# A change to a kernel

A Trainium2 kernel in raw Bass. Each change is traced through the code before it is run; then its result is given, and at the end why.

## The inputs

From the reference program:

~~~python
kernel_name = 'mk_vit_tower_cls_d1_tok_img768_r4_f83ebf'
~~~

The reference program's inputs, by name, type and shape:

~~~text
x: float32 [16, 3, 128, 128]
cls_tok: float32 [1, 1, 192]
L0_tok_W: float32 [192, 768]
L0_tok_b: float32 [192]
L0_attn_qkv_w: float32 [192, 576]
L0_attn_qkv_b: float32 [576]
L0_attn_proj_w: float32 [192, 192]
L0_attn_proj_b: float32 [192]
L0_ffn_Wg: float32 [192, 8]
L0_ffn_bg: float32 [8]
L0_ffn_W1: float32 [8, 192, 768]
L0_ffn_b1: float32 [8, 768]
L0_ffn_W2: float32 [8, 768, 192]
L0_ffn_b2: float32 [8, 192]
~~~

## The kernel

This version passes the check below. Parts that the changes do not touch are left out, as marked.

~~~python
import concourse.bass as bass
from concourse import mybir
from contextlib import ExitStack
F32 = mybir.dt.float32
U32 = mybir.dt.uint32
I32 = mybir.dt.int32
BF16 = mybir.dt.bfloat16
ALU = mybir.AluOpType
ACT = mybir.ActivationFunctionType
AX = mybir.AxisListType
B = 16
C_IN, IMG, PATCH = 3, 128, 16
NPATCH = (IMG // PATCH) ** 2
N = NPATCH + 1
D = 192
DH_, DL_ = 128, D - 128
KT = PATCH * PATCH * C_IN // 128
H, DH = 12, 16
HH = H // 2
CH = HH * DH
VA = DH + 1
XW = N + VA
PAIRS = B // 2
ITERS = 6
E, HID = 8, 768
MT = HID // 128
TILES = PAIRS + 1
NTOK = B * N
ROWS = 128
TOPK = 2
SLOTS = 128
ST = (TOPK * NTOK + E * (SLOTS - 1)) // SLOTS
G = TOPK * TILES
# ... lines 34 to 36 left out
EPS = 1e-5
# ... lines 38 to 40 left out
class Area:
    def __init__(self, tensor):
        self.tensor, self.used = tensor, 0
    def take(self, n):
        self.used += n
        return self.tensor[:, self.used - n:self.used]
    def again(self):
        self.used = 0
def build(nc, xp, cls_tok, tok_w, tok_b, qkv_w, qk_b, v_b, proj_w, proj_b, wg, bg, w1, b1, w2, b2, out):
    ctx = ExitStack()
    with ctx:
        def sb(name, shape, dt=F32):
            return ctx.enter_context(nc.sbuf_tensor(name, shape, dt))
        def sem(name):
            return ctx.enter_context(nc.semaphore(name))
        tokw = sb("tokw", [128, KT, D])
        tokb = sb("tokb", [128, D])
# ... lines 58 to 65 left out
        wg_h = sb("wg_h", [DH_, E])
        wg_l = sb("wg_l", [DL_, E])
        bgb = sb("bgb", [128, E])
        ident = sb("ident", [128, 128])
        ones = sb("ones", [1, N])
        mask = sb("mask", [CH, HH])
        hid = sb("hid", [128, TILES, D])
# ... lines 73 to 80 stand in the diff
        xT_l = sb("xT_l", [DL_, 2, N])
        qT = [front.take(4 * N).rearrange("p (f m n) -> p f m n", f=2, m=2) for s in range(2)]
        kT = [front.take(4 * N)[0:CH].rearrange("p (f m n) -> p f m n", f=2, m=2) for s in range(2)]
        spare = sb("spare", [128, 4 * HH * N])
        kbd = [t.rearrange("p (f m h n) -> p f m h n", f=2, m=2, h=HH) for t in (front.take(4 * HH * N), spare[:, :])]
# ... lines 86 to 91 left out
        wall = sb("wall", [ROWS, B * H, VA])
        csum = sb("csum", [N, B * H])
        mx2 = sb("mx2", [N, 2])
        grow = sb("grow", [1, 4])
# ... lines 96 to 101 stand in the diff
        V = [spare[0:N, HH * N * c:HH * N * (c + 1)].rearrange("p (h n) -> p h n", n=N) for c in range(4)]
        Fin = [area.take(HH * N).rearrange("p (h n) -> p h n", n=N) for c in range(4)]
        den = sb("den", [N, 2, H])
        rden = sb("rden", [N, 2, H])
        ctxv = sb("ctxv", [N, 2, D])
        cT_h = sb("cT_h", [DH_, 2, NPATCH])
# ... lines 108 to 119 stand in the diff
        ysum = area.take(D)
        yout = [area.take(D) for p in range(2)]
# ... lines 122 to 129 stand in the diff
        topf = sb("topf", [128, TILES, TOPK])
        gk = sb("gk", [128, 4, TILES])
        chosen = sb("chosen", [128, TOPK, TILES, E])
# ... lines 133 to 167 left out
        token_of = sb("token_of", [128, 2, TOPK, TILES], BF16)
        npad_row = sb("npad_row", [128, 1])
        tri_e = sb("tri_e", [128, E, E])
        before = sb("before", [128, 128])
        before_b = sb("before_b", [128, 128], BF16)
        ones_b = sb("ones_b", [128, 128], BF16)
        w1h = big[:, 0:E * HID].rearrange("p (e n) -> p e n", e=E)
        w1l = big[0:DL_ + 1, E * HID:2 * E * HID].rearrange("p (e n) -> p e n", e=E)
        w2a = sb("w2a", [128, E, MT * D])
        x2_rows = nc.dram_tensor("x2_rows", (NTOK, D), F32).ap()
        sums = nc.dram_tensor("sums", (NTOK + SLOTS, D), F32).ap()
        sx = [ctx.enter_context(nc.psum_tensor(f"sx{m}", [128, 2, 512], F32)) for m in range(2)]
        bank = [ctx.enter_context(nc.psum_tensor(f"bank{b}", [128, 512], F32)) for b in range(4)]
        half_heads = [sx[m][0:N, :, 0:HH * N].rearrange("p b (h n) -> p b h n", n=N) for m in range(2)]
        gram = [sx[m][0:N, :, 0:HH * XW].rearrange("p b (h n) -> p b h n", n=XW) for m in range(2)]
        HP, HTP = sx
        XP, YP = bank[0], bank[1:3]
        P = [sx[c // 2][0:N, c % 2, 0:HH * N] for c in range(4)]
# ... lines 186 to 196 stand in the diff
            sem(n) for n in ("emb_done", "emb_free", "stat_ok", "mv_ok"))
        eps_ok, sqrt_ok, rstd_ok = (sem(n) for n in ("eps_ok", "sqrt_ok", "rstd_ok"))
        xncls_ok, clsT_done, clsT_ok, xn_ok, xnT_done, xT_ok = (
            sem(n) for n in ("xncls_ok", "clsT_done", "clsT_ok", "xn_ok", "xnT_done", "xT_ok"))
        qk_done, v_done, q_ok, k_ok, kbd_ok, vx_ok = (
            sem(n) for n in ("qk_done", "v_done", "q_ok", "k_ok", "kbd_ok", "vx_ok"))
# ... lines 203 to 209 left out
        t_ok, p1_done, qs_ok, sm_ok, v_ok, p2_done, fin_ok = (
            sems(n, 4) for n in ("t_ok", "p1_done", "qs_ok", "sm_ok", "v_ok", "p2_done", "fin_ok"))
        hb_ok, wv_done, den_ok, rden_ok, ctx_ok, ctxT_done, cT_ok, proj_done, h2_ok, stat2_ok, mv2_ok = (
            sem(n) for n in ("hb_ok", "wv_done", "den_ok", "rden_ok", "ctx_ok", "ctxT_done", "cT_ok", "proj_done",
                             "h2_ok", "stat2_ok", "mv2_ok"))
        eps2_ok, sqrt2_ok, rstd2_ok, x2_ok, x2T_done, x2T_ok = (
            sem(n) for n in ("eps2_ok", "sqrt2_ok", "rstd2_ok", "x2_ok", "x2T_done", "x2T_ok"))
        logit_done, logit_ok, top_ok, topi_ok, topf_ok, gdiff_ok, gexp_ok = (
            sem(n) for n in ("logit_done", "logit_ok", "top_ok", "topi_ok", "topf_ok", "gdiff_ok", "gexp_ok"))
        token_ok, inp_idx_ok, b2_in, ysum_ok, gsplit_ok, found_ok = (
            sem(n) for n in ("token_ok", "inp_idx_ok", "b2_in", "ysum_ok", "gsplit_ok", "found_ok"))
        chosen_ok, count_ok, total_done, rank_done = (
            sem(n) for n in ("chosen_ok", "count_ok", "total_done",
                             "rank_done"))
        sge_ok, in_j_ok, slot_p_ok, in_p_ok, val_ok = (
# ... lines 225 to 232 stand in the diff
            sem(n) for n in ("xe_done", "xe_ok", "l1_done", "h_ok", "hT_done", "hT_ok", "l2_done", "y_ok"))
        block = ctx.enter_context(nc.Block())
# ... lines 235 to 240 stand in the diff
            return [(dram[(2 * t + m) * N + 1:(2 * t + m + 1) * N, :], slice(m * NPATCH, (m + 1) * NPATCH))
                    for m in range(2)]
# ... lines 243 to 272 stand in the diff
        @block.gpsimd
        def _(pool):
            pool.memset(ident[:, :], 0.0).then_inc(ident_zero, 1)
            pool.memset(mask[:, :], 1.0).then_inc(mask_one, 1)
            pool.memset(tri_e[:, :, :], 1.0).then_inc(tri_ok, 1)
            pool.memset(before[:, :], 1.0).then_inc(before_ok, 1)
# ... lines 279 to 281 left out
            for m in range(2):
                pool.wait_ge(eidx_ok, 5 + m)
                pool.iota(i_img[m * NPATCH:(m + 1) * NPATCH, 0:PAIRS], pattern=[[2, PAIRS]], base=m,
                          channel_multiplier=0).then_inc(eidx_ok, 1)
            pool.wait_ge(eidx_ok, 7)
            pool.iota(i_img[:, PAIRS:TILES], pattern=[[0, 1]], base=0, channel_multiplier=1).then_inc(eidx_ok, 1)
            for m in range(2):
                pool.wait_ge(eidx_ok, 8 + m)
                pool.iota(i_tok[m * NPATCH:(m + 1) * NPATCH], pattern=[[0, 1]], base=1,
# ... lines 291 to 298 stand in the diff
            pool.wait_ge(mask_one, 1)
            pool.affine_select(out=mask[:, :], in_=mask[:, :], compare_op=ALU.is_ge, fill=0.0, base=0,
                               pattern=[[-DH, HH]], channel_multiplier=1).then_inc(mask_half, 1)
# ... lines 302 to 306 left out
                               pattern=[[1, E], [-1, E]], channel_multiplier=0).then_inc(tri_ok, 1)
            pool.wait_ge(before_ok, 1)
            pool.affine_select(out=before[:, :], in_=before[:, :], compare_op=ALU.is_ge, fill=0.0, base=-1,
# ... lines 310 to 315 stand in the diff
                    pool.tensor_tensor(
                        kbd[s][0:CH, f], kT[s][:, f].unsqueeze(2).broadcast_to([CH, 2, HH, N]),
                        mask[:, :].unsqueeze(1).unsqueeze(3).broadcast_to([CH, 2, HH, N]), ALU.mult,
# ... lines 319 to 335 left out
            def gather(j):
                if j >= XINS:
                    pool.wait_ge(xe_done, j - XINS + 1)
                pool.indirect_dma_start(out=xin[j % XINS], out_offset=None, in_=x2_rows,
# ... lines 340 to 349 stand in the diff
                    pool.wait_ge(add_out, 16 * j)
                pool.indirect_dma_start(out=sums, out_offset=bass.IndirectOffsetOnAxis(ap=idx_add[:, j:j + 1], axis=0),
                                        in_=yout[j % 2], in_offset=None, compute_op=ALU.add).then_inc(add_out, 16)
# ... lines 353 to 355 left out
        def _(act):
            for dst, src in ((tokb[:, :], tok_b.partition_broadcast(128)),
                             (wqkv_h[:, :], qkv_w[0:DH_, :]), (wqkv_l[:, :], qkv_w[DH_:D, :]),
                             (qkb[:, :], qk_b), (vb[:, :], v_b.partition_broadcast(128)),
                             (wp_h[:, :], proj_w[0:DH_, :]), (wp_l[:, :], proj_w[DH_:D, :]),
                             (pb[:, :], proj_b.partition_broadcast(128)),
                             (wg_h[:, :], wg[0:DH_, :]), (wg_l[:, :], wg[DH_:D, :]),
# ... lines 363 to 370 stand in the diff
            act.wait_ge(clsT_done, 1)
            for k, (dst, rows) in enumerate(((xT_h, DH_), (xT_l, DL_))):
                act.copy(dst[:, :, NPATCH], bank[0][0:rows, k * 16:k * 16 + 2]).then_inc(clsT_ok, 1)
# ... lines 374 to 405 left out
            def attention(i, s, first, more):
                if more:
                    transposed_x(i + 1)
                if not first:
                    transpose_out(i - 1, 1)
                exponential(i, 0)
                if more:
                    qk_out(i + 1, 1 - s)
                if not first:
                    gram_out(i - 1, 1)
                transpose_out(i, 0)
                gram_out(i, 0)
# ... lines 418 to 423 stand in the diff
                attention(2 * ii + 2, 0, False, True)
            attention(PAIRS - 1, 1, False, False)
            transpose_out(PAIRS - 1, 1)
            gram_out(PAIRS - 1, 1)
            def square_out(g):
                for c in range(4):
                    act.wait_ge(p1_done[c], g + 1)
                    act.mul(Qs[c][0:N, :, :].rearrange("p h n -> p (h n)"), P[c], BETA).then_inc(qs_ok[c], 1)
            def context_out(j):
                act.wait_ge(ctxT_done, j + 1)
                for k, (dst, dstc, rows) in enumerate(((cT_h, cTc_h, DH_), (cT_l, cTc_l, DL_))):
                    settled(act)
# ... lines 436 to 456 stand in the diff
                act.wait_ge(xe_done, j + 1)
                if not isinstance(j, int) or j:
                    act.wait_ge(l1_done, j)
                act.copy(xe_h, XP[:, 0:SLOTS]).then_inc(xe_ok, 1)
                act.copy(xe_l[0:DL_], XP[0:DL_, SLOTS:2 * SLOTS]).then_inc(xe_ok, 1)
# ... lines 462 to 473 left out
            hidden_out(ST - 1)
        @block.vector
        def _(dve):
            dve.memset(ones[:, :], 1.0).then_inc(ones_ok, 1)
            dve.memset(mv[:, :, :], 1.0).then_inc(mv_init, 1)
# ... lines 479 to 508 stand in the diff
                    rows = 128 if t < PAIRS else B
                    dve.bn_aggr(dst[0:rows, t, :], stats[0:rows, t, :]).then_inc(mv_sem, 1)
                dve.wait_ge(mv_sem, TILES)
            with dve.Fori(0, PAIRS // 2) as it:
# ... lines 513 to 526 left out
            dve.tensor_scalar(xncls[:, :], hid[0:B, PAIRS, :], mv[0:B, PAIRS, 0:1], rstd[0:B, PAIRS:TILES],
                              ALU.subtract, ALU.mult).then_inc(xncls_ok, 1)
            def normalise(i):
                if not isinstance(i, int) or i:
                    dve.wait_ge(xnT_done, i)
                dve.tensor_scalar(xn[:, :], hid[:, i, :], mv[:, i, 0:1], rstd[:, i:i + 1] if isinstance(i, int) else
# ... lines 533 to 538 stand in the diff
                                  AX.X, ALU.max).then_inc(rmax_ok, 1)
                dve.wait_ge(rmax_ok, 2 * i + m + 1)
# ... lines 541 to 552 left out
            def column_sums(i, m):
                dve.wait_ge(xtv_ok, 2 * i + m + 1)
                settled(dve)
                dve.tensor_reduce(csum[:, bass.ds((2 * i + m) * H, H)], xtv[m][0:N, :, 0:N],
                                  AX.X, ALU.add).then_inc(csum_ok, 1)
            def attention(i, first, norm):
                maximum(i, 0)
                values(i, 0)
                if not first:
# ... lines 562 to 571 stand in the diff
            attention(PAIRS - 2, False, False)
            attention(PAIRS - 1, False, False)
            column_sums(PAIRS - 1, 1)
            dve.wait_ge(csum_ok, B)
# ... lines 576 to 596 left out
            def middle(g, c):
                dve.wait_ge(qs_ok[c], g + 1)
                dve.scalar_tensor_tensor(Sm[c][0:N, :, :].rearrange("p h n -> p (h n)"),
                                         T[c][0:N, :, :].rearrange("p h n -> p (h n)"), 28.0 * KAPPA, P[c],
                                         ALU.mult, ALU.add).then_inc(sm_ok[c], 1)
            def close(g, c, dst, done):
                dve.wait_ge(p2_done[c], g + 1)
                dve.wait_ge(v_ok[c], g + 1)
                dve.scalar_tensor_tensor(dst[c][0:N, :, :].rearrange("p h n -> p (h n)"),
                                         V[c][:, :, :].rearrange("p h n -> p (h n)"), CV, P[c],
                                         ALU.mult, ALU.add).then_inc(done[c], 1)
            def context(j):
                dve.wait_ge(wv_done, j + 1)
                prod = bank[0][0:N, 0:2 * H * VA].rearrange("p (g v) -> p g v", v=VA)
                dve.tensor_scalar(den[:, :, :].rearrange("p m h -> p (m h)"), prod[:, :, VA - 1],
                                  -0.25 / KAPPA, 1e-8, ALU.mult, ALU.max).then_inc(den_ok, 1)
                dve.wait_ge(den_ok, j + 1)
                dve.reciprocal(rden[:, :, :], den[:, :, :]).then_inc(rden_ok, 1)
                dve.wait_ge(rden_ok, j + 1)
                dve.scalar_tensor_tensor(
# ... lines 617 to 653 stand in the diff
            with dve.Fori(1, PAIRS - 1) as j:
# ... lines 655 to 683 stand in the diff
            dve.tensor_copy(topf[:, :, :], topi[:, :, 0:TOPK]).then_inc(topf_ok, 1)
            dve.wait_ge(topf_ok, 1)
            dve.wait_ge(gexp_ok, 1)
            dve.tensor_scalar(gk[:, 0, :], gk[:, 1, :], 1.0, None, ALU.add).then_inc(gate_step, 1)
# ... lines 688 to 802 left out
        def _(pe):
            def two(dst, st_h, st_l, mv_h, mv_l):
# ... lines 805 to 818 stand in the diff
            pe.transpose(bank[0][:, 0:B], xncls[:, 0:DH_], ident[0:B, 0:B])
            pe.transpose(bank[0][0:DL_, B:2 * B], xncls[:, DH_:D], ident[0:B, 0:B]).then_inc(clsT_done, 1)
            pe.wait_ge(clsT_ok, 2)
            def transpose_x(i):
                pe.wait_ge(xn_ok, i + 1)
                if not isinstance(i, int) or i:
                    pe.wait_ge(xT_ok, 2 * i)
                    pe.wait_ge(k_ok, 2 * i)
                pe.transpose(bank[0][:, 0:128], xn[:, 0:DH_], ident[:, :])
                pe.transpose(bank[0][0:DL_, 128:256], xn[:, DH_:D], ident[:, :]).then_inc(xnT_done, 1)
# ... lines 829 to 843 left out
            def scores(i, s, m):
# ... lines 845 to 850 left out
                for f in range(2):
                    last = pe.matmul(sx[m][0:N, f, 0:HH * N], qT[s][:, f, m, :],
                                     kbd[s][:, f, m, :, :].rearrange("p h n -> p (h n)"), start=True, stop=True)
                last.then_inc(score_done, 1)
            def transposes(i, m):
                pe.wait_ge(exp_ok, 2 * i + m + 1)
                for h in range(H):
                    last = pe.transpose(sx[m][0:N, h // HH, N * (h % HH):N * (h % HH) + N], xexp[m][:, h, :],
                                        ident[0:N, 0:N])
                last.then_inc(xt_done, 1)
            def products(i, m):
                pe.wait_ge(xtv_ok, 2 * i + m + 1)
                pe.wait_ge(vx_ok, 2 * i + m + 1)
                for h in range(H):
# ... lines 865 to 874 stand in the diff
                    project_qk(i + 1)
                if not first:
                    products(i - 1, 1)
                transposes(i, 0)
                if more:
                    project_v(i + 1, 0)
                scores(i, s, 1)
# ... lines 882 to 897 stand in the diff
            pe.wait_ge(ones_ok, 1)
            for a in range(2):
                last = pe.transpose(bank[2][0:1, a * N:a * N + N], mx2[:, a:a + 1], ident[0:N, 0:N])
            last.then_inc(gmaxT_done, 1)
            pe.wait_ge(gscale_ok, 1)
            pe.matmul(bank[2][0:N, 256:257], ones[:, :], grow2[0:1, 1:2], start=True, stop=True).then_inc(gbc_done, 1)
            def square(g, c):
                pe.wait_ge(t_ok[c], g + 1)
                for h in range(HH):
                    last = pe.matmul(P[c][:, N * h:N * h + N], T[c][:, h, :], T[c][:, h, :], start=True, stop=True)
                last.then_inc(p1_done[c], 1)
            def product(g, c):
                pe.wait_ge(qs_ok[c], g + 1)
                pe.wait_ge(sm_ok[c], g + 1)
                for h in range(HH):
                    last = pe.matmul(P[c][:, N * h:N * h + N], Qs[c][:, h, :], Sm[c][:, h, :], start=True, stop=True)
                last.then_inc(p2_done[c], 1)
            def apply(j):
                for c in range(4):
                    pe.wait_ge(fin_ok[c], j + 1)
                    for h in range(HH):
                        n = HH * c + h
                        last = pe.matmul(bank[0][0:N, VA * n:VA * n + VA], Fin[c][:, h, :],
                                         wall[:, bass.ds(2 * H * j + n, 1), :].rearrange("p a v -> p (a v)"),
                                         start=True, stop=True)
                last.then_inc(wv_done, 1)
            def transpose_context(j):
                pe.wait_ge(ctx_ok, j + 1)
                for m in range(2):
                    pe.transpose(bank[1][:, N * m:N * m + N], ctxv[:, m, 0:DH_], ident[0:N, 0:N])
                    last = pe.transpose(bank[1][0:DL_, 130 + N * m:130 + N * m + N], ctxv[:, m, DH_:D],
                                        ident[0:N, 0:N])
                last.then_inc(ctxT_done, 1)
            def project_context(j):
# ... lines 932 to 982 stand in the diff
            rank = bank[1][:, 0:G * E].rearrange("p (g e) -> p g e", e=E)
            pe.matmul(rank, before_b[:, :], chosen_b[:, :, :], start=True, stop=False)
            for g in range(G - 1):
                last = pe.matmul(rank[:, g + 1:G, :], ones_b[:, :],
# ... lines 987 to 989 left out
            def by_slot(dst, values):
                for g in range(G):
                    rows = 128 if g % TILES < PAIRS else B
                    last = pe.matmul(dst, in_p[0:rows, g, :], values[0:rows, g, :], start=(g == 0), stop=(g == G - 1))
# ... lines 994 to 1085 left out
~~~

## The check

Each version is built for the chip and then run in the instruction-level simulator with its race detector on. The run must end, and the outputs must be finite and agree with the reference within bounds. A version can fail by a data race, a semaphore race, a deadlock, NaN or inf, wrong values, a read of memory that it has not written, or a refusal by the build. The simulator fills memory that was never written with NaN and refuses most reads of bytes that still belong to an earlier tile.

## Change 1, to the kernel above

~~~diff
--- before.py
+++ after.py
@@ -73,8 +73,7 @@
         mv = sb("mv", [128, TILES, 2])
         rstd = sb("rstd", [128, TILES])
         stat = sb("stat", [128, TILES, 6])
-        front = Area(sb("front", [128, 2 * (KT * 128 + 2 * H * N + H * XW) + 4 * HH * N + 16 * N]))
-        patch = [front.take(KT * 128).rearrange("p (k n) -> p k n", k=KT) for s in range(2)]
+        front = Area(sb("front", [128, 2 * (2 * H * N + H * XW) + 4 * HH * N + 16 * N]))
         xn = sb("xn", [128, D])
         xncls = sb("xncls", [B, D])
         xT_h = sb("xT_h", [DH_, 2, N])
@@ -96,6 +95,8 @@
         grow2 = sb("grow2", [1, 2])
         cscale = sb("cscale", [N, 1])
         area = Area(sb("area", [ROWS, 16 * HH * N]))
+        patch = [area.take(KT * 128).rearrange("p (k n) -> p k n", k=KT) for t in range(PAIRS)]
+        area.again()
         T = [area.take(HH * N).rearrange("p (h n) -> p h n", n=N) for c in range(4)]
         Qs = [area.take(HH * N).rearrange("p (h n) -> p h n", n=N) for c in range(4)]
         Sm = [area.take(HH * N).rearrange("p (h n) -> p h n", n=N) for c in range(4)]
@@ -108,12 +109,12 @@
         cT_l = sb("cT_l", [DL_, 2, NPATCH])
         cTc_h = sb("cTc_h", [DH_, B])
         cTc_l = sb("cTc_l", [DL_, B])
-        mv2 = sb("mv2", [128, TILES, 2])
-        rstd2 = sb("rstd2", [128, TILES])
-        stat2 = sb("stat2", [128, TILES, 6])
+        stat2 = sb("stat2", [128, 2, 6])
+        mv2 = sb("mv2", [128, 2, 2])
+        std2 = sb("std2", [128, 2])
+        rstd2 = sb("rstd2", [128, 2])
         area.again()
         front.again()
-        x2 = area.take(TILES * D).rearrange("p (t d) -> p t d", d=D)
         hs = area.take(HID)
         hT = area.take(HID).rearrange("p (m n) -> p m n", m=MT)
         xin = [area.take(D) for p in range(XINS)]
@@ -122,8 +123,9 @@
         xe_h = area.take(SLOTS)
         xe_l = area.take(SLOTS)[0:DL_ + 1]
         b2t = front.take(E * D).rearrange("p (e d) -> p e d", e=E)
-        x2T_h = front.take(NTOK)
-        x2T_l = front.take(NTOK)[0:DL_]
+        x2 = [front.take(D) for k in range(2)]
+        x2T_h = front.take(128)
+        x2T_l = front.take(128)[0:DL_]
         logit = sb("logit", [128, TILES, E])
         top = sb("top", [128, TILES, 8])
         topi = sb("topi", [128, TILES, 8], U32)
@@ -186,11 +188,11 @@
         def sems(prefix, n):
             return [sem(f"{prefix}{k}") for k in range(n)]
         w_in, consts_in = sem("w_in"), sem("consts_in")
-        patch_in, cls_in = sems("patch_in", 2), sem("cls_in")
+        patch_in, cls_in = sems("patch_in", PAIRS), sem("cls_in")
         ident_zero, ident_ok, mask_one, mask_half, mask_ok, eidx_ok, tri_ok, before_ok = (
             sem(n) for n in ("ident_zero", "ident_ok", "mask_one", "mask_half", "mask_ok", "eidx_ok", "tri_ok",
                              "before_ok"))
-        zero_ok, tiles_zero = sem("zero_ok"), sem("tiles_zero")
+        zero_ok, rows_zero, tiles_zero = sem("zero_ok"), sem("rows_zero"), sem("tiles_zero")
         ones_ok, mv_init, qbs_ok, logit_zero = (
             sem(n) for n in ("ones_ok", "mv_init", "qbs_ok", "logit_zero"))
         emb_done, emb_free, stat_ok, mv_ok = (
@@ -225,8 +227,8 @@
             sem(n) for n in ("sge_ok", "in_j_ok", "slot_p_ok", "in_p_ok", "val_ok"))
         inv_done, pad_ok, idx_ok, gslot_ok, tcmp_ok, texp_ok, texpi_ok, xones_ok = (
             sem(n) for n in ("inv_done", "pad_ok", "idx_ok", "gslot_ok", "tcmp_ok", "texp_ok", "texpi_ok", "xones_ok"))
-        w2_in, w1_in, x2_out, sums_init, add_out, out_done = (
-            sem(n) for n in ("w2_in", "w1_in", "x2_out", "sums_init", "add_out", "out_done"))
+        w2_in, w1_in, rows_out, add_out, out_done = (
+            sem(n) for n in ("w2_in", "w1_in", "rows_out", "add_out", "out_done"))
         get_in = sems("get_in", XINS)
         scale_step, place_step, gate_step = (sem(n) for n in ("scale_step", "place_step", "gate_step"))
         xe_done, xe_ok, l1_done, h_ok, hT_done, hT_ok, l2_done, y_ok = (
@@ -235,6 +237,8 @@
         CONSTS = 11 * 16
         def settled(eng):
             eng.wait_ge(consts_in, CONSTS)
+        def rows_before(t):
+            return 16 + 64 * t
         def by_row(dram, t):
             if t == PAIRS:
                 return [(dram[0:NTOK, :].rearrange("(i n) d -> i n d", n=N)[:, 0, :], slice(0, B))]
@@ -243,30 +247,34 @@
         @block.sync
         def _(sp):
             sp.dma_start(tokw[:, :, :], tok_w).then_inc(w_in, 16)
-            sp.dma_start(patch[0][:, :, :], xp[0]).then_inc(patch_in[0], 16)
-            sp.dma_start(patch[1][:, :, :], xp[1]).then_inc(patch_in[1], 16)
+            for t in range(PAIRS):
+                sp.dma_start(patch[t][:, :, :], xp[t]).then_inc(patch_in[t], 16)
             sp.dma_start(hid[0:B, PAIRS, :], cls_tok[0, 0:1, :].partition_broadcast(B)).then_inc(cls_in, 16)
-            with sp.Fori(1, PAIRS // 2) as it:
-                for p in range(2):
-                    sp.wait_ge(emb_done, 2 * it + p - 1)
-                    sp.dma_start(patch[p][:, :, :], xp[2 * it + p]).then_inc(patch_in[p], 16)
+            sp.wait_ge(emb_done, PAIRS)
             sp.dma_start(w2a[:, :, :], w2).then_inc(w2_in, 16)
+            sp.wait_ge(consts_in, CONSTS)
+            sp.dma_start(sums[NTOK:NTOK + SLOTS, :], tokb[:, :]).then_inc(rows_out, 16)
             for c in range(4):
-                sp.wait_ge(t_ok[c], ITERS * (PAIRS - 1) + 1)
-            sp.dma_start(w1h, w1[:, 0:DH_, :].rearrange("e p n -> p e n")).then_inc(w1_in, 16)
-            sp.dma_start(w1l[0:DL_], w1[:, DH_:D, :].rearrange("e p n -> p e n")).then_inc(w1_in, 16)
-            sp.dma_start(w1l[DL_:DL_ + 1], b1.rearrange("e n -> (e n)").unsqueeze(0).rearrange(
-                "a (e n) -> a e n", e=E)).then_inc(w1_in, 16)
+                sp.wait_ge(t_ok[c], 1)
             sp.dma_start(b2t, b2.rearrange("e d -> (e d)").partition_broadcast(128).rearrange(
                 "p (e d) -> p e d", e=E)).then_inc(b2_in, 16)
-            for t in range(TILES):
+            def token_rows(t):
                 sp.wait_ge(x2_ok, t + 1)
                 for rows, part in by_row(x2_rows, t):
-                    sp.dma_start(rows, x2[part, t, :]).then_inc(x2_out, 16)
-            for t in range(TILES):
+                    sp.dma_start(rows, x2[t // PAIRS][part, :]).then_inc(rows_out, 16)
                 for rows, part in by_row(sums, t):
-                    sp.dma_start(rows, hid[part, t, :]).then_inc(sums_init, 16)
-            sp.dma_start(sums[NTOK:NTOK + SLOTS, :], hid[:, 0, :]).then_inc(sums_init, 16)
+                    sp.dma_start(rows, hid[part, t, :]).then_inc(rows_out, 16)
+            for t in range(PAIRS - 1):
+                token_rows(t)
+                if t == PAIRS - 3:
+                    for c in range(4):
+                        sp.wait_ge(t_ok[c], ITERS * (PAIRS - 1) + 1)
+                    sp.dma_start(w1h, w1[:, 0:DH_, :].rearrange("e p n -> p e n")).then_inc(w1_in, 16)
+                    sp.dma_start(w1l[0:DL_], w1[:, DH_:D, :].rearrange("e p n -> p e n")).then_inc(w1_in, 16)
+                    sp.dma_start(w1l[DL_:DL_ + 1], b1.rearrange("e n -> (e n)").unsqueeze(0).rearrange(
+                        "a (e n) -> a e n", e=E)).then_inc(w1_in, 16)
+            for t in (PAIRS - 1, PAIRS):
+                token_rows(t)
             sp.wait_ge(add_out, 16 * ST)
             sp.dma_start(out.rearrange("b n d -> (b n) d"), sums[0:NTOK, :]).then_inc(out_done, 16)
             sp.wait_ge(out_done, 16)
@@ -291,8 +299,6 @@
                           channel_multiplier=1).then_inc(eidx_ok, 1)
             pool.wait_ge(eidx_ok, 10)
             pool.iota(i_pad, pattern=[[0, 1]], base=NTOK, channel_multiplier=1).then_inc(eidx_ok, 1)
-            for tile in T + Qs + Sm + Fin:
-                pool.memset(tile[:, :, :], 0.0).then_inc(tiles_zero, 1)
             pool.wait_ge(ident_zero, 1)
             pool.affine_select(out=ident[:, :], in_=ident[:, :], compare_op=ALU.not_equal, fill=1.0, base=0,
                                pattern=[[-1, 128]], channel_multiplier=1).then_inc(ident_ok, 1)
@@ -310,6 +316,15 @@
                                pattern=[[1, 128]], channel_multiplier=-1).then_inc(before_ok, 1)
             pool.wait_ge(eidx_ok, 11)
             pool.tensor_copy(iota_f[:, :], iota_i[:, :]).then_inc(eidx_ok, 1)
+            pool.wait_ge(eidx_ok, 12)
+            for s in range(2):
+                pool.memset(qT[s][CH:ROWS], 0.0).then_inc(rows_zero, 1)
+                pool.memset(kbd[s][CH:ROWS], 0.0).then_inc(rows_zero, 1)
+            pool.wait_ge(rows_zero, 4)
+            pool.memset(wall[:, :, :], 0.0).then_inc(rows_zero, 1)
+            pool.wait_ge(emb_done, PAIRS)
+            for tile in T + Qs + Sm + Fin:
+                pool.memset(tile[:, :, :], 0.0).then_inc(tiles_zero, 1)
             def spread_k(i, s):
                 pool.wait_ge(k_ok, 2 * i + 2)
                 for f in range(2):
@@ -340,10 +355,9 @@
                                         in_offset=bass.IndirectOffsetOnAxis(ap=idx_get[:, j:j + 1], axis=0),
                                         ).then_inc(get_in[j % XINS], 16)
             pool.wait_ge(idx_ok, 2)
-            pool.wait_ge(x2_out, 16 * (2 * PAIRS + 1))
+            pool.wait_ge(rows_out, rows_before(PAIRS) + 32)
             for j in range(XINS):
                 gather(j)
-            pool.wait_ge(sums_init, 16 * (2 * PAIRS + 2))
             for j in range(ST):
                 pool.wait_ge(y_ok, j + 1)
                 if j:
@@ -363,8 +377,6 @@
                              (bgb[:, :], bg.partition_broadcast(128))):
                 act.dma_start(dst, src).then_inc(consts_in, 16)
             act.wait_ge(consts_in, CONSTS)
-            act.wait_ge(zero_ok, 7)
-            act.wait_ge(tiles_zero, 16)
             act.mul(qbs[:, :], qkb[:, 0:2], DH ** -0.5).then_inc(qbs_ok, 1)
             act.wait_ge(eps_ok, 1)
             act.activation(rstd[:, :], rstd[:, :], ACT.Sqrt).then_inc(sqrt_ok, 1)
@@ -418,6 +430,8 @@
                 exponential(i, 1)
             transposed_x(0)
             qk_out(0, 0)
+            act.wait_ge(rows_zero, 5)
+            act.wait_ge(zero_ok, 2)
             attention(0, 0, True, True)
             with act.Fori(0, PAIRS // 2 - 1) as ii:
                 attention(2 * ii + 1, 1, False, True)
@@ -436,21 +450,31 @@
                     src = bank[1][0:rows, 130 * k:130 * k + 130].rearrange("p (m n) -> p m n", m=2)
                     act.copy(dst[:, :, :], src[:, :, 0:NPATCH]).then_inc(cT_ok, 1)
                     act.copy(dstc[:, bass.ds(2 * j, 2)], src[:, :, NPATCH]).then_inc(cT_ok, 1)
+            act.wait_ge(tiles_zero, 16)
             with act.Fori(0, ITERS) as g:
                 square_out(g)
-            with act.Fori(1, PAIRS) as j:
-                with act.Fori(0, ITERS) as it:
-                    square_out(ITERS * j + it)
-                context_out(j - 1)
-            context_out(PAIRS - 1)
-            act.wait_ge(eps2_ok, 1)
-            act.activation(rstd2[:, :], rstd2[:, :], ACT.Sqrt).then_inc(sqrt2_ok, 1)
-            for t in range(TILES):
-                rows = 128 if t < PAIRS else B
+            def deviation(t, k):
+                act.wait_ge(eps2_ok, t + 1)
+                settled(act)
+                act.activation(std2[:, k:k + 1], std2[:, k:k + 1], ACT.Sqrt).then_inc(sqrt2_ok, 1)
+            def transposed_x2(t, rows):
                 act.wait_ge(x2T_done, t + 1)
                 for k, (dst, r) in enumerate(((x2T_h, DH_), (x2T_l, DL_))):
-                    act.copy(dst[:, 128 * t:128 * t + rows],
-                             bank[t % 2][0:r, 128 * k:128 * k + rows]).then_inc(x2T_ok, 1)
+                    act.copy(dst[:, 0:rows], bank[3][0:r, 128 * k:128 * k + rows]).then_inc(x2T_ok, 1)
+            with act.Fori(1, PAIRS) as j:
+                for it in range(ITERS):
+                    square_out(ITERS * j + it)
+                    if it == 1:
+                        context_out(j - 1)
+                    if it == 4:
+                        deviation(j - 1, 0)
+                    if it == 5:
+                        transposed_x2(j - 1, 128)
+            context_out(PAIRS - 1)
+            deviation(PAIRS - 1, 0)
+            deviation(PAIRS, 1)
+            transposed_x2(PAIRS - 1, 128)
+            transposed_x2(PAIRS, B)
             act.wait_ge(gdiff_ok, 1)
             act.activation(gk[:, 1, :], gk[:, 0, :], ACT.Exp).then_inc(gexp_ok, 1)
             def tokens_out(j):
@@ -479,30 +503,14 @@
             dve.memset(mv2[:, :, :], 1.0).then_inc(mv_init, 1)
             dve.memset(chosen[:, :, :, :], 0.0).then_inc(mv_init, 1)
             dve.memset(ones_b[:, :], 1.0).then_inc(mv_init, 1)
-            dve.wait_ge(before_ok, 2)
-            dve.tensor_copy(before_b[:, :], before[:, :]).then_inc(mv_init, 1)
-            dve.wait_ge(eidx_ok, 12)
-            for r in range(TOPK):
-                dve.tensor_copy(token_of[:, 0, r, :], timg).then_inc(token_ok, 1)
-            dve.memset(token_of[:, 1, :, PAIRS:TILES], 0.0).then_inc(token_ok, 1)
-            dve.tensor_copy(token_of[:, 1, :, 0:PAIRS], ttok.unsqueeze(2).broadcast_to([128, TOPK, PAIRS]),
-                            ).then_inc(token_ok, 1)
-            dve.wait_ge(token_ok, 4)
-            dve.tensor_scalar(npad_row[:, :], pad_row, -1.0, None, ALU.mult).then_inc(pad_ok, 1)
             dve.memset(logit[:, :, :], 0.0).then_inc(logit_zero, 1)
             for m in range(2):
                 dve.memset(xtv[m][:, :, :], 0.0).then_inc(emb_free, 1)
-            for s in range(2):
-                dve.memset(qT[s][CH:ROWS], 0.0).then_inc(zero_ok, 1)
-                dve.memset(kbd[s][CH:ROWS], 0.0).then_inc(zero_ok, 1)
-            dve.memset(wall[:, :, :], 0.0).then_inc(zero_ok, 1)
             dve.wait_ge(emb_free, 2)
             for m in range(2):
                 dve.memset(xtv[m][0:N, :, XW - 1:XW], 1.0).then_inc(zero_ok, 1)
             dve.wait_ge(consts_in, CONSTS)
-            dve.wait_ge(mv_init, 5)
-            dve.wait_ge(tiles_zero, 16)
-            dve.wait_ge(zero_ok, 7)
+            dve.wait_ge(mv_init, 4)
             def mean_variance(stats, dst, stats_sem, mv_sem):
                 dve.wait_ge(stats_sem, TILES)
                 for t in range(TILES):
@@ -533,6 +541,16 @@
                                   rstd[:, bass.ds(i, 1)], ALU.subtract, ALU.mult).then_inc(xn_ok, 1)
             normalise(0)
             normalise(1)
+            dve.wait_ge(before_ok, 2)
+            dve.tensor_copy(before_b[:, :], before[:, :]).then_inc(before_ok, 1)
+            dve.wait_ge(eidx_ok, 12)
+            for r in range(TOPK):
+                dve.tensor_copy(token_of[:, 0, r, :], timg).then_inc(token_ok, 1)
+            dve.memset(token_of[:, 1, :, PAIRS:TILES], 0.0).then_inc(token_ok, 1)
+            dve.tensor_copy(token_of[:, 1, :, 0:PAIRS], ttok.unsqueeze(2).broadcast_to([128, TOPK, PAIRS]),
+                            ).then_inc(token_ok, 1)
+            dve.wait_ge(token_ok, 4)
+            dve.tensor_scalar(npad_row[:, :], pad_row, -1.0, None, ALU.mult).then_inc(pad_ok, 1)
             def maximum(i, m):
                 dve.wait_ge(score_done, 2 * i + m + 1)
                 dve.tensor_reduce(rmax[:, m, :].rearrange("p (f h) -> p f h", f=2), half_heads[m],
@@ -562,10 +580,11 @@
                     column_sums(i - 1, 1)
                     dve.wait_ge(gram_done, 2 * i)
                 values(i, 1)
+                if norm:
+                    normalise(i + 2)
                 maximum(i, 1)
                 column_sums(i, 0)
-                if norm:
-                    normalise(i + 2)
+            dve.wait_ge(zero_ok, 2)
             attention(0, True, True)
             with dve.Fori(1, PAIRS - 2) as i:
                 attention(i, False, True)
@@ -617,37 +636,71 @@
                     ctxv[:, :, :].rearrange("p m (h d) -> p (m h) d", d=DH), prod[:, :, 0:DH], -0.25 / KAPPA,
                     rden[:, :, :].rearrange("p m h -> p (m h)").unsqueeze(2).broadcast_to([N, 2 * H, DH]),
                     ALU.mult, ALU.mult).then_inc(ctx_ok, 1)
-            def residual(j, rows):
-                dve.wait_ge(proj_done, j + 1)
-                dve.tensor_tensor(hid[0:rows, j, :], bank[2][0:rows, 0:D], hid[0:rows, j, :],
+            def residual(t, rows):
+                dve.wait_ge(proj_done, t + 1)
+                dve.tensor_tensor(hid[0:rows, t, :], bank[2][0:rows, 0:D], hid[0:rows, t, :],
                                   ALU.add).then_inc(h2_ok, 1)
-                dve.wait_ge(h2_ok, j + 1)
-                settled(dve)
-                dve.bn_stats(stat2[0:rows, j, :], hid[0:rows, j, :]).then_inc(stat2_ok, 1)
+            def residual_written(t):
+                dve.wait_ge(h2_ok, t + 1)
+            def statistics(t, k, rows):
+                dve.bn_stats(stat2[0:rows, k, :], hid[0:rows, t, :]).then_inc(stat2_ok, 1)
+            def statistics_written(t):
+                dve.wait_ge(stat2_ok, t + 1)
+            def variance(t, k, rows):
+                dve.bn_aggr(mv2[0:rows, k, :], stat2[0:rows, k, :]).then_inc(mv2_ok, 1)
+                dve.wait_ge(mv2_ok, t + 1)
+                dve.tensor_scalar(std2[0:rows, k:k + 1], mv2[0:rows, k, 1:2], EPS, None, ALU.add).then_inc(eps2_ok, 1)
+            def layer_norm(t, k, rows):
+                dve.wait_ge(sqrt2_ok, t + 1)
+                dve.reciprocal(rstd2[0:rows, k:k + 1], std2[0:rows, k:k + 1]).then_inc(rstd2_ok, 1)
+                dve.wait_ge(rstd2_ok, t + 1)
+                if k == 0:
+                    dve.wait_ge(rows_out, rows_before(t))
+                dve.tensor_scalar(x2[k][0:rows, :], hid[0:rows, t, :], mv2[0:rows, k, 0:1], rstd2[0:rows, k:k + 1],
+                                  ALU.subtract, ALU.mult).then_inc(x2_ok, 1)
+            def logits(t, rows):
+                dve.wait_ge(logit_done, t + 1)
+                dve.tensor_tensor(logit[0:rows, t, :], bank[3][0:rows, 256:256 + E], bgb[0:rows, :],
+                                  ALU.add).then_inc(logit_ok, 1)
             def pair(j, tail, more):
                 g0 = ITERS * j
-                for c in range(4):
-                    middle(g0, c)
-                for c in range(4):
-                    close(g0, c, T, t_ok)
-                if tail:
-                    context(j - 1)
-                with dve.Fori(1, ITERS - 1) as it:
+                def middles(g):
                     for c in range(4):
-                        middle(g0 + it, c)
+                        middle(g, c)
+                def closes(g, dst, done):
                     for c in range(4):
-                        close(g0 + it, c, T, t_ok)
-                for c in range(4):
-                    middle(g0 + ITERS - 1, c)
-                for c in range(4):
-                    if more:
+                        close(g, c, dst, done)
+                if not tail:
+                    with dve.Fori(0, ITERS - 1) as it:
+                        middles(g0 + it)
+                        closes(g0 + it, T, t_ok)
+                else:
+                    for it in range(ITERS - 1):
+                        if it == 3:
+                            residual_written(j - 1)
+                        middles(g0 + it)
+                        if it == 3:
+                            statistics(j - 1, 0, 128)
+                            statistics_written(j - 1)
+                        if it == 4:
+                            layer_norm(j - 1, 0, 128)
+                        closes(g0 + it, T, t_ok)
+                        if it == 0:
+                            context(j - 1)
+                        if it == 2:
+                            residual(j - 1, 128)
+                        if it == 3:
+                            variance(j - 1, 0, 128)
+                middles(g0 + ITERS - 1)
+                if more:
+                    for c in range(4):
                         dve.wait_ge(sm_ok[c], g0 + ITERS)
                         start(j + 1, c)
-                for c in range(4):
-                    close(g0 + ITERS - 1, c, Fin, fin_ok)
+                closes(g0 + ITERS - 1, Fin, fin_ok)
                 if tail:
-                    residual(j - 1, 128)
+                    logits(j - 1, 128)
             dve.wait_ge(hb_ok, 2)
+            dve.wait_ge(tiles_zero, 16)
             for c in range(4):
                 start(0, c)
             pair(0, False, True)
@@ -655,29 +708,31 @@
                 pair(j, True, True)
             pair(PAIRS - 1, True, False)
             context(PAIRS - 1)
+            def greatest(tiles):
+                for t in tiles:
+                    dve.max(top[:, t, :], logit[:, t, :]).then_inc(top_ok, 1)
+                dve.wait_ge(top_ok, tiles[-1] + 1)
+                for t in tiles:
+                    dve.max_index(topi[:, t, :], top[:, t, :], logit[:, t, :]).then_inc(topi_ok, 1)
+            dve.wait_ge(logit_zero, 1)
+            dve.wait_ge(logit_ok, PAIRS - 1)
+            greatest(range(PAIRS - 1))
             residual(PAIRS - 1, 128)
             residual(PAIRS, B)
-            mean_variance(stat2, mv2, stat2_ok, mv2_ok)
-            dve.tensor_scalar(rstd2[:, :], mv2[:, :, 1], EPS, None, ALU.add).then_inc(eps2_ok, 1)
-            dve.wait_ge(sqrt2_ok, 1)
-            dve.reciprocal(rstd2[:, :], rstd2[:, :]).then_inc(rstd2_ok, 1)
-            dve.wait_ge(rstd2_ok, 1)
-            for t in range(TILES):
-                rows = 128 if t < PAIRS else B
-                dve.tensor_scalar(x2[0:rows, t, :], hid[0:rows, t, :], mv2[0:rows, t, 0:1],
-                                  rstd2[0:rows, t:t + 1], ALU.subtract, ALU.mult).then_inc(x2_ok, 1)
-            dve.wait_ge(logit_done, 1)
-            dve.wait_ge(logit_zero, 1)
-            lp = bank[3][:, 0:TILES * E].rearrange("p (t e) -> p t e", e=E)
-            dve.tensor_tensor(logit[:, 0:PAIRS, :], lp[:, 0:PAIRS, :],
-                              bgb[:, :].unsqueeze(1).broadcast_to([128, PAIRS, E]), ALU.add).then_inc(logit_ok, 1)
-            dve.tensor_tensor(logit[0:B, PAIRS, :], lp[0:B, PAIRS, :], bgb[0:B, :], ALU.add).then_inc(logit_ok, 1)
-            dve.wait_ge(logit_ok, 2)
-            for t in range(TILES):
-                dve.max(top[:, t, :], logit[:, t, :]).then_inc(top_ok, 1)
-            dve.wait_ge(top_ok, TILES)
-            for t in range(TILES):
-                dve.max_index(topi[:, t, :], top[:, t, :], logit[:, t, :]).then_inc(topi_ok, 1)
+            residual_written(PAIRS - 1)
+            statistics(PAIRS - 1, 0, 128)
+            residual_written(PAIRS)
+            statistics(PAIRS, 1, B)
+            statistics_written(PAIRS - 1)
+            variance(PAIRS - 1, 0, 128)
+            statistics_written(PAIRS)
+            variance(PAIRS, 1, B)
+            layer_norm(PAIRS - 1, 0, 128)
+            layer_norm(PAIRS, 1, B)
+            logits(PAIRS - 1, 128)
+            logits(PAIRS, B)
+            dve.wait_ge(logit_ok, TILES)
+            greatest(range(PAIRS - 1, TILES))
             dve.tensor_tensor(gk[:, 0, :], top[:, :, 1], top[:, :, 0], ALU.subtract).then_inc(gdiff_ok, 1)
             dve.memset(xe_l[DL_:DL_ + 1], 1.0).then_inc(xones_ok, 1)
             dve.wait_ge(topi_ok, TILES)
@@ -805,14 +860,13 @@
                 pe.matmul(dst, st_h, mv_h, start=True, stop=False)
                 return pe.matmul(dst, st_l, mv_l, start=False, stop=True)
             pe.wait_ge(w_in, 16)
-            with pe.Fori(0, PAIRS // 2) as it:
-                for p in range(2):
-                    pe.wait_ge(patch_in[p], 16 * it + 16)
-                    pe.wait_ge(emb_free, 2 * it + p + 1)
-                    for k in range(KT):
-                        last = pe.matmul(bank[p][:, 0:D], patch[p][:, k, :], tokw[:, k, :],
-                                         start=(k == 0), stop=(k == KT - 1))
-                    last.then_inc(emb_done, 1)
+            for t in range(PAIRS):
+                pe.wait_ge(patch_in[t], 16)
+                pe.wait_ge(emb_free, t + 1)
+                for k in range(KT):
+                    last = pe.matmul(bank[t % 2][:, 0:D], patch[t][:, k, :], tokw[:, k, :],
+                                     start=(k == 0), stop=(k == KT - 1))
+                last.then_inc(emb_done, 1)
             pe.wait_ge(ident_ok, 1)
             pe.wait_ge(consts_in, CONSTS)
             pe.wait_ge(xncls_ok, 1)
@@ -865,10 +919,8 @@
                     last = pe.matmul(sx[m][0:N, h // HH, XW * (h % HH):XW * (h % HH) + XW],
                                      xtv[m][:, h, 0:N], xtv[m][:, h, :], start=True, stop=True)
                 last.then_inc(gram_done, 1)
-            def attention(i, s, first, more):
+            def attention(i, s, first, more, more2):
                 scores(i, s, 0)
-                if more:
-                    transpose_x(i + 1)
                 if not first:
                     transposes(i - 1, 1)
                 if more:
@@ -882,16 +934,22 @@
                 products(i, 0)
                 if more:
                     project_v(i + 1, 1)
+                if more2:
+                    transpose_x(i + 2)
             transpose_x(0)
             project_qk(0)
             project_v(0, 0)
             project_v(0, 1)
-            pe.wait_ge(zero_ok, 7)
-            attention(0, 0, True, True)
-            with pe.Fori(0, PAIRS // 2 - 1) as ii:
-                attention(2 * ii + 1, 1, False, True)
-                attention(2 * ii + 2, 0, False, True)
-            attention(PAIRS - 1, 1, False, False)
+            transpose_x(1)
+            pe.wait_ge(rows_zero, 5)
+            pe.wait_ge(zero_ok, 2)
+            attention(0, 0, True, True, True)
+            with pe.Fori(0, PAIRS // 2 - 2) as ii:
+                attention(2 * ii + 1, 1, False, True, True)
+                attention(2 * ii + 2, 0, False, True, True)
+            attention(PAIRS - 3, 1, False, True, True)
+            attention(PAIRS - 2, 0, False, True, False)
+            attention(PAIRS - 1, 1, False, False, False)
             transposes(PAIRS - 1, 1)
             products(PAIRS - 1, 1)
             pe.wait_ge(gmax_ok, 2)
@@ -932,51 +990,48 @@
                 pe.wait_ge(cT_ok, 4 * j + 4)
                 two(bank[2][:, 0:D], cT_h[:, :, :].rearrange("p m n -> p (m n)"),
                     cT_l[:, :, :].rearrange("p m n -> p (m n)"), wp_h[:, :], wp_l[:, :]).then_inc(proj_done, 1)
-            def pair(j, tail):
-                g0 = ITERS * j
+            def transpose_x2(t, k, rows):
+                pe.wait_ge(x2_ok, t + 1)
+                pe.transpose(bank[3][:, 0:rows], x2[k][0:rows, 0:DH_], ident[0:rows, 0:rows])
+                pe.transpose(bank[3][0:DL_, 128:128 + rows], x2[k][0:rows, DH_:D],
+                             ident[0:rows, 0:rows]).then_inc(x2T_done, 1)
+            def router(t, rows):
+                pe.wait_ge(x2T_ok, 2 * t + 2)
+                two(bank[3][0:rows, 256:256 + E], x2T_h[:, 0:rows], x2T_l[:, 0:rows],
+                    wg_h[:, :], wg_l[:, :]).then_inc(logit_done, 1)
+            pe.wait_ge(tiles_zero, 16)
+            with pe.Fori(0, ITERS) as g:
                 for c in range(4):
-                    if tail:
-                        pe.wait_ge(fin_ok[c], j)
-                    square(g0, c)
-                if tail:
-                    apply(j - 1)
+                    square(g, c)
                 for c in range(4):
-                    product(g0, c)
-                with pe.Fori(1, ITERS - 1) as it:
+                    product(g, c)
+            with pe.Fori(1, PAIRS) as j:
+                for it in range(ITERS):
                     for c in range(4):
-                        square(g0 + it, c)
+                        if it == 0:
+                            pe.wait_ge(fin_ok[c], j)
+                        square(ITERS * j + it, c)
+                    if it == 0:
+                        apply(j - 1)
+                    if it == 1:
+                        transpose_context(j - 1)
+                    if it == 2:
+                        project_context(j - 1)
+                    if it == 5:
+                        transpose_x2(j - 1, 0, 128)
                     for c in range(4):
-                        product(g0 + it, c)
-                for c in range(4):
-                    square(g0 + ITERS - 1, c)
-                if tail:
-                    transpose_context(j - 1)
-                for c in range(4):
-                    product(g0 + ITERS - 1, c)
-                if tail:
-                    project_context(j - 1)
-            pair(0, False)
-            with pe.Fori(1, PAIRS) as j:
-                pair(j, True)
+                        product(ITERS * j + it, c)
+                router(j - 1, 128)
             apply(PAIRS - 1)
             transpose_context(PAIRS - 1)
             project_context(PAIRS - 1)
             pe.wait_ge(h2_ok, PAIRS)
             two(bank[2][0:B, 0:D], cTc_h[:, :], cTc_l[:, :], wp_h[:, :], wp_l[:, :]).then_inc(proj_done, 1)
-            for t in range(TILES):
-                rows = 128 if t < PAIRS else B
-                pe.wait_ge(x2_ok, t + 1)
-                if t >= 2:
-                    pe.wait_ge(x2T_ok, 2 * (t - 1))
-                pe.transpose(bank[t % 2][:, 0:rows], x2[0:rows, t, 0:DH_], ident[0:rows, 0:rows])
-                pe.transpose(bank[t % 2][0:DL_, 128:128 + rows], x2[0:rows, t, DH_:D],
-                             ident[0:rows, 0:rows]).then_inc(x2T_done, 1)
-            for t in range(TILES):
-                cols = slice(128 * t, 128 * t + (128 if t < PAIRS else B))
-                pe.wait_ge(x2T_ok, 2 * t + 2)
-                last = two(bank[3][0:cols.stop - cols.start, E * t:E * t + E], x2T_h[:, cols], x2T_l[:, cols],
-                           wg_h[:, :], wg_l[:, :])
-            last.then_inc(logit_done, 1)
+            transpose_x2(PAIRS - 1, 0, 128)
+            router(PAIRS - 1, 128)
+            pe.wait_ge(logit_ok, PAIRS)
+            transpose_x2(PAIRS, 1, B)
+            router(PAIRS, B)
             pe.wait_ge(count_ok, 1)
             pe.matmul(bank[2][:, 0:E], ones_b[:, :], count_b[:, :], start=True, stop=True).then_inc(total_done, 1)
             pe.wait_ge(chosen_ok, 2 * TOPK + 1)
~~~

### Trace

1. The hunks, in order.
 - `front` loses the patch slots. `patch` becomes eight slots in `area`, followed by `area.again()`.
 - `stat2`, `mv2` and `rstd2` shrink to two columns, and a new `std2` [128, 2] appears. `x2` (two slots), `x2T_h` and `x2T_l` move into `front`.
 - Semaphores: `patch_in` has eight, `rows_zero` is new, and `rows_out` replaces `x2_out` and `sums_init`.
 - SP: all patches load at once, and a `token_rows(t)` helper streams x2 and hid rows.
 - Pool: memsets of qT, kbd and wall arrive, and the tile memsets wait for `emb_done`.
 - ACT: `deviation` and `transposed_x2` run per pair.
 - DVE: memsets and token setup move, and layer norm and logits run per pair.
 - PE: the embedding is unrolled, `transpose_x` runs earlier, and x2 and the router run inside the pairs on bank[3].

2. Space. KT = 6, so `patch` takes 8 × 768 = 6144 floats, and `area` has 16 × 6 × 65 = 6240. It fits. T, Qs, Sm and Fin share those bytes. Pool runs `pool.wait_ge(emb_done, PAIRS)` before their memsets, so all eight tiles' matmuls have completed. DVE, ACT and PE each wait `tiles_zero` 16 before using them.

3. Embedding. For t = 0 and 1, `emb_free` 1 and 2 come from the two xtv memsets; t = 2 waits 3 and t = 7 waits 8. These are the old values `2 * it + p + 1`. Each `patch_in[t]` gets a single 16.

4. Zeroing. Pool gives four increments for qT and kbd, then wall makes `rows_zero` 5. PE and ACT wait 5 before `attention(0)`, the first score and the first wall write. `zero_ok` now has two increments from the xtv ones columns, and all printed waits ask for 2. Pool's `spread_k` follows the memsets in program order and writes only rows 0:CH. `mv_init` counts mv, mv2, chosen and ones_b, which is 4, matching the new wait.

5. Can the earlier `transpose_x` deadlock?
 - PE `attention(0)` ends with `transpose_x(2)`, which waits `xn_ok` 3, `xT_ok` 4 and `k_ok` 4. DVE's `normalise(2)` in `attention(0)` sits before `maximum(0, 1)` and needs `xnT_done` 2, given by `transpose_x(1)` before the loop. ACT's `transposed_x(1)` and `qk_out(1)` are in its own `attention(0)`.
 - Middle trip i = 3: `transpose_x(5)` needs `normalise(5)`, issued in DVE `attention(3)`, which needs `transpose_x(4)` from PE `attention(2)`.
 - Last: i = 5 transposes tile 7 and i = 6 has `more2` False. The PE loop covers 1 to 4.
 - It also stays after `project_v(i + 1, 1)` in program order, so `xnT_done` still implies those xT reads are complete. The PSUM bank of V is in left-out lines.

6. Row counts. `rows_out` starts with 16 for the tokb copy. Each tile t < 8 adds four DMAs, or 64; tile 8 adds 32. `layer_norm(t)` with k = 0 waits 16 + 64t: 16, 80, ..., 464. That is the total of everything issued, because `token_rows(t)` is gated by `x2_ok` t + 1, so no later DMA can fill the count. Pool's gathers wait 528 + 32 = 560, the full total. SP's stop at t = 5 waits `t_ok` 43, met by `start(7, c)` at the end of pair 6, which does not depend on tile 6's rows.

7. The per-pair chain, j = 1.
 - it 0: DVE `context(0)`. it 1: PE transposes and ACT `context_out(0)`. it 2: PE projects and DVE `residual(0)`.
 - it 3: statistics and variance. it 4: ACT `deviation(0, 0)` follows `square_out(10)`, and DVE `layer_norm(0)` follows the middles that need those squares.
 - it 5: PE `transpose_x2` and ACT `transposed_x2`; the router and logits then end the pair.
 Every wait points to earlier work, and j = 7 repeats the order.
 bank[3] is protected: `layer_norm(t)` follows `logits(t - 1)` on DVE, so `x2_ok` t + 1 implies the bank was read. Before tile 8, PE has `pe.wait_ge(logit_ok, PAIRS)`.

8. `front` reuse. b2t covers floats 0 to 1536, x2 up to 1920, x2T up to 2176. These were qT, kT and part of kbd[0], ending at 2600. b2t waits `t_ok[c]` 1, after `start(0, c)`, when the attention scores have been consumed.

9. `std2`: who writes it before each read? It is a new tensor, `std2 = sb("std2", [128, 2])`, so no unchanged left-out line can name it, and it has its own storage. The DVE memset list covers mv2 but not std2. Its only writer ahead of ACT is `dve.tensor_scalar(std2[0:rows, k:k + 1], mv2[0:rows, k, 1:2], EPS, ...)`.
 - Column 0: rows = 128 for every t < 8, so it is filled before each `deviation(t, 0)`.
 - Column 1: written only by `variance(PAIRS, 1, B)`, with B = 16, so only partitions 0 to 15.
 The reader is `act.activation(std2[:, k:k + 1], std2[:, k:k + 1], ACT.Sqrt)`, called as `deviation(PAIRS, 1)`. It takes all 128 partitions of column 1. Partitions 16 to 127 have never been written.

10. Does another line close this? The removed code computed `rstd2[:, :]` from all of `mv2[:, :, 1]`, with mv2 preset to 1.0, so every row was finite. The new writer is narrowed to `0:rows` while the Sqrt stayed at full height. The mv2 memset survives but no longer feeds std2's lower rows. `layer_norm(PAIRS, 1, B)` uses only rows 0:16, so the final output would not carry the NaN, but the Sqrt itself reads 112 unwritten words.

11. The remaining tail. `logit` is zeroed in full, so `dve.max` on tile 8 reads finite rows. `x2[1]` is written and read on 16 rows. `x2T` for tile 8 is copied and read at 16 columns.

12. Forecast. The printed waits close the synchronisation that could be traced. The read in step 9 is certain on every schedule: `deviation(PAIRS, 1)` reads std2[16:128, 1] without any write to it. The simulator fills it with NaN, so the fault may show as a NaN entering Sqrt, but its nature is a read of never-written memory.

Verdict before the run: it reads memory that it has not written, or goes out of bounds (chance of passing: 5 in 100).

### Result

The version read memory that it had not written, or went out of bounds.

~~~text
RuntimeError: Attempt to read data for sbuf tensor std2 (id: 50) accessed memory that's partially uninitialized
~~~

## Trying a fix

Step 9 found it: tensor `std2` in the message is partially uninitialized because `variance(PAIRS, 1, B)` fills 16 partitions of column 1, while `deviation(PAIRS, 1)` reads 128. The Sqrt can take the writer's rows; `layer_norm` needs no others.

~~~diff
--- before.py
+++ after.py
@@ -454,8 +454,8 @@
             with act.Fori(0, ITERS) as g:
                 square_out(g)
-            def deviation(t, k):
+            def deviation(t, k, rows):
                 act.wait_ge(eps2_ok, t + 1)
                 settled(act)
-                act.activation(std2[:, k:k + 1], std2[:, k:k + 1], ACT.Sqrt).then_inc(sqrt2_ok, 1)
+                act.activation(std2[0:rows, k:k + 1], std2[0:rows, k:k + 1], ACT.Sqrt).then_inc(sqrt2_ok, 1)
             def transposed_x2(t, rows):
                 act.wait_ge(x2T_done, t + 1)
@@ -468,10 +468,10 @@
                         context_out(j - 1)
                     if it == 4:
-                        deviation(j - 1, 0)
+                        deviation(j - 1, 0, 128)
                     if it == 5:
                         transposed_x2(j - 1, 128)
             context_out(PAIRS - 1)
-            deviation(PAIRS - 1, 0)
-            deviation(PAIRS, 1)
+            deviation(PAIRS - 1, 0, 128)
+            deviation(PAIRS, 1, B)
             transposed_x2(PAIRS - 1, 128)
             transposed_x2(PAIRS, B)
~~~

The Sqrt of tile 8 now reads and writes exactly the 16 rows that `variance` wrote, and the other tiles keep 128. No semaphore count, order or allocation changes, and the printed readers of `rstd2` and `x2` use the same rows. The remaining risk is a fault that the first one hid: the tail after this Sqrt had not run, and the new places in `area` and `front` meet left-out lines there. A pass is likely. Chance of passing: 83 in 100.

The patched version passed the check.

The pass confirms that the narrowed Sqrt removes the refused read and that the tail behind it meets the check; the patched version was not run on a chip. The patch cures the fault: the unwritten rows are no longer read, and no wait or overlap is given up. Left over is `dve.memset(mv2[:, :, :], 1.0)`: the printed readers of `mv2` take `0:rows`, so the preset looks spare, though its increment still counts towards `mv_init` 4.

## Why change 1 failed

The check demands that every row an activation such as this Sqrt reads has been written, even where the result is discarded. Before the change the Sqrt over all of `rstd2` met this, because its input came from every row of `mv2`, preset to 1.0.

On a chip (not run) the code points to no harm: `layer_norm(PAIRS, 1, B)` reads only `std2[0:rows, ...]`, so the roots of leftover bytes would be discarded.

The trace in hindsight. The forecast was right. Step 9 decided it, by setting the write on B rows against the full-height Sqrt, and step 10 holds. Step 1 is false where it says "`x2` (two slots), `x2T_h` and `x2T_l` move into `front`": only `x2` moves there from `area`. `x2T_h` and `x2T_l` were already `front.take(NTOK)` and shrink from 1040 columns to 128. Nothing later rests on that slip, and step 8's 2176 and 2600 recount correctly. Steps 3 and 5 lean partly on left-out lines, for the later `emb_free` increments and ACT's `transposed_x`. So do step 4, for the first write of `wall`, and steps 6 and 8, for the `t_ok` increments in the body of `start`. The message settles step 12's doubt about how the fault shows: as an uninitialized read. The patched version keeps the rest of the schedule, which passed the same check.

To carry over. When a batched computation is split per tile and a writer is narrowed to `0:rows`, check that each later full-height reader of the new buffer still has all its rows written, and whether the old preset still feeds them.
